# A change to a kernel

A Trainium2 kernel in raw Bass. Each change is traced through the code before it is run; then its result is given, and at the end why.

## The inputs

From the reference program:

~~~python
kernel_name = 'mk_flamingo_gated_d2_seqx_r8_9332f6'
~~~

The reference program's inputs, by name, type and shape:

~~~text
x: float32 [16, 128, 128]
ctx_512: float32 [16, 77, 64]
g_xattn: float32 [2]
g_ffn: float32 [2]
L0_xattn_Wq: float32 [128, 128]
L0_xattn_Wkv: float32 [256, 64]
L0_xattn_Wo: float32 [128, 128]
L0_ffn_gate_w: float32 [128, 8]
L0_ffn_w1: float32 [8, 128, 512]
L0_ffn_w2: float32 [8, 512, 128]
L1_xattn_Wq: float32 [128, 128]
L1_xattn_bq: float32 [128]
L1_xattn_Wk: float32 [64, 128]
L1_xattn_bk: float32 [128]
L1_xattn_Wv: float32 [64, 128]
L1_xattn_bv: float32 [128]
L1_xattn_Wo: float32 [128, 128]
L1_xattn_bo: float32 [128]
L1_ffn_Wr: float32 [8, 128]
L1_ffn_br: float32 [8]
L1_ffn_W1: float32 [8, 512, 128]
L1_ffn_b1: float32 [8, 512]
L1_ffn_W2: float32 [8, 128, 512]
L1_ffn_b2: float32 [8, 128]
L1_ffn_gamma: float32 [128]
L1_ffn_beta: float32 [128]
~~~

## The kernel

This version passes the check below. Parts that the changes do not touch are left out, as marked.

~~~python
from contextlib import ExitStack
import concourse.bass as bass
from concourse import mybir
F32 = mybir.dt.float32
I32 = mybir.dt.int32
U32 = mybir.dt.uint32
BF16 = mybir.dt.bfloat16
ALU = mybir.AluOpType
ACT = mybir.ActivationFunctionType
AX = mybir.AxisListType
P = 128
B = 16
D = 128
# ... lines 14 to 17 left out
HD = D // H
# ... lines 19 to 22 left out
SCALE = HD ** -0.5
# ... lines 24 to 26 left out
ROW = D + 1 + 8
NT = 39
UN = 4
G = 4
NC = 3
KC = 27
KS = 25
SL = 32
M = G * SL
# ... lines 36 to 41 left out
class Step:
    def __init__(self, c, i=None):
        self.c, self.i = c, i
    def back(self, n):
        return Step(self.c - n, self.i)
    def at(self, mult, add=0):
        v = self.c * mult + add
        return v if self.i is None else self.i * (UN * mult) + v
    def lap(self, n, mult, add=0):
        v = (self.c // n) * mult + add
        return v if self.i is None else self.i * (UN // n * mult) + v
    def slot(self, n):
        return self.c % n
class Stage:
    def __init__(self, sem, n, every=1, base=0):
        self.sem, self.n, self.every, self.base = sem, n, every, base
    def wait(self, eng, b, k=None):
        v = b.lap(self.every, self.n, self.base + (self.n if k is None else k))
        if not isinstance(v, int) or v > self.base:
            eng.wait_ge(self.sem, v)
class Ring:
# ... lines 63 to 67 left out
    def wait(self, eng, b):
        r = b.slot(UN)
        v = b.lap(UN, self.per, self.per + self.done[r])
        if not isinstance(v, int) or v > self.done[r]:
            eng.wait_ge(self.sems[r], v)
def pipeline(eng, n, lead, deep, step):
    for s in range(n + deep):
        step(Step(s))
def build(nc, a, out):
    ctx = ExitStack()
    with ctx:
        def sb(name, shape, dt=F32):
            return ctx.enter_context(nc.sbuf_tensor(name, shape, dt))
        def sem(name):
            return ctx.enter_context(nc.semaphore(name))
        x = sb("x", [P, B * D])
        xfa = sb("xfa", [P, B, ROW])
# ... lines 85 to 106 left out
        xn = [sb(f"xn{r}", [P, D]) for r in range(2)]
        xnT = sb("xnT", [P, T])
        stats = [sb(f"stats{r}", [P, 6]) for r in range(2)]
        mv = sb("mv", [P, UN, 2])
        rstd = sb("rstd", [P, 4, 2])
        mx = [sb(f"mx{r}", [P, H]) for r in range(2)]
# ... lines 113 to 119 stand in the diff
        oh = sb("oh", [P, 4, E])
        mb = sb("mb", [P, 2, E], BF16)
        cum = sb("cum", [P, E], BF16)
        gap = sb("gap", [P, B])
        gexp = sb("gexp", [P, B])
        gden = sb("gden", [P, B])
        w01 = sb("w01", [P, B * 2])
        w01g = sb("w01g", [P, B * 2])
        rk = sb("rk", [P, 2, E])
# ... lines 129 to 155 left out
        ob = [sb(f"ob{r}", [P, 2, D]) for r in range(UN)]
# ... lines 157 to 163 left out
        ident = sb("ident", [P, P])
# ... lines 165 to 167 left out
        less = sb("less", [P, G, SL], BF16)
        keep = sb("keep", [M, NC, G * HD])
        keep_v = sb("keep_v", [M, NC, G, G * HD])
        of_head = sb("of_head", [P, 7 * G])
        rows = sb("rows", [P, G, G])
        mask = sb("mask", [P, G])
        wide = sb("wide", [P, 512], BF16)
# ... lines 175 to 186 left out
        zero_row = sb("zero_row", [P, ROW])
        g_in = sb("g_in", [P, 4])
        tg = sb("tg", [P, 4])
# ... lines 190 to 210 left out
        banks = ctx.enter_context(nc.psum_tensor("banks", [P, 8 * 512], F32))
        bank = [banks[:, 512 * i:512 * (i + 1)] for i in range(8)]
        xg_dram = nc.dram_tensor("xg_rows", [E * REGION, ROW], F32, kind="Internal").ap()
        o_dram = [nc.dram_tensor(f"o_rows{l}", [NPAIR + NT * P, D], F32, kind="Internal").ap() for l in range(2)]
        ld = {k: sem("ld_" + k) for k in
              ("x0", "x1", "x2", "x3", "ctx", "w0", "g0", "w1", "wa1", "wa2", "wb1", "wb2", "bias")}
# ... lines 217 to 223 stand in the diff
        def tell(eng, name):
            eng.sem_inc(told[name], 1)
        def hear(eng, name):
            eng.wait_ge(told[name], 1)
        def say(ins, name):
            ins.then_inc(told[name], 1)
        counts = {e: 0 for e in own}
        def linker(eng, name):
            def link(ins):
                counts[name] += 1
                ins.then_inc(own[name], 1)
                eng.wait_ge(own[name], counts[name])
            return link
# ... lines 237 to 249 stand in the diff
        l_nrm, l_gam, l_res = sem("l_nrm"), sem("l_gam"), sem("l_res")
        l_store, l_bet = sem("l_store"), sem("l_bet")
        def rings(name, per, n):
            sems = [sem(f"{name}{r}") for r in range(UN)]
            return [Ring(sems, per, l * n) for l in range(2)]
        s_xg = rings("s_xg", 16, NT)
        s_os = rings("s_os", 16, NT)
        s_ob = rings("s_ob", 32, B)[0]
# ... lines 258 to 263 left out
        def seq(b):
            return slice(b.c * D, (b.c + 1) * D)
        def live(b):
            return 0 <= b.c < B
        def steps(step, more=lambda s: None):
            for s in range(B + 2):
                step(Step(s))
# ... lines 271 to 280 left out
        def live_pair(b):
            return b.c % 2 == 1 and live(b)
        def chosen(s):
            if s.c >= B:
                return THIRD if s.c == B else None
            return s.back(6) if live_pair(s.back(6)) else None
        def placed(s):
            if s.c > B:
                return THIRD
            return s.back(7) if live_pair(s.back(7)) else None
        LAST, PRIOR, THIRD, FOURTH = Step(B - 1), Step(B - 3), Step(B - 5), Step(B - 7)
        LOGITS, COUNT = 2 * T, 2 * T + 2 * E
# ... lines 293 to 312 left out
        def _(sp):
# ... lines 314 to 336 left out
            def attention():
                S = layers[1]
                for c in range(B):
                    s = Step(c)
                    S["cmb"].wait(sp, s.back(UN))
                    for k in range(2):
                        sp.dma_start(ob[s.slot(UN)][:, k, :], o_dram[0][k * NTOK + c * T:k * NTOK + (c + 1) * T, :])\
                            .then_inc(s_ob[s.slot(UN)], 16)
            def load_tiles(l):
# ... lines 346 to 351 left out
                def tile(t):
# ... lines 353 to 358 left out
                    sp.dma_start(xg[t.slot(UN)][:, :], xg_dram[bass.ds(r, P), :]).then_inc(s_xg[l][t.slot(UN)], 16)
# ... lines 360 to 362 left out
            for e in range(E):
                sp.dma_start(xg_dram[e * REGION:e * REGION + P, :], zero_row[:, :]).then_inc(s_zero, 16)
# ... lines 365 to 369 left out
            layers[1]["ex"].wait(sp, Step(B - 1))
# ... lines 371 to 388 left out
        def _(pool):
            link = linker(pool, "pool")
            def fill(out_, pattern, base, mult, keep=ALU.not_equal, value=1.0):
                link(pool.affine_select(out=out_, in_=out_, compare_op=keep, fill=value, base=base,
                                        pattern=pattern, channel_multiplier=mult))
            def iota(out_, pattern, base, mult):
                pool.iota(out_, pattern=pattern, base=base, channel_multiplier=mult,
                          allow_small_or_imprecise_dtypes=True).then_inc(own["pool"], 1)
                counts["pool"] += 1
            link(pool.memset(wide[:, :], 1.0))
            tell(pool, "wide")
            link(pool.memset(ident[:, :], 0.0))
            fill(ident[:, :], [[-1, P]], 0, 1)
            tell(pool, "ident")
            link(pool.memset(rows[:, :, :], 1.0))
            fill(rows[:, :, :], [[-HD, G], [-32, G]], 0, 1, ALU.is_ge, 0.0)
            fill(rows[:, :, :], [[HD, G], [32, G]], HD - 1, -1, ALU.is_ge, 0.0)
            link(pool.memset(zero_row[:, :], 0.0))
            tell(pool, "rows")
            link(pool.memset(keep[:, :, :], 1.0))
            for lo, hi, first in ((0, 1, 0), (1, NC, KC - KS)):
                part_ = keep[:, lo:hi, :].rearrange("p c (j d) -> p c j d", j=G)
                fill(part_, [[0, hi - lo], [-SL, G], [0, HD]], -first, 1, ALU.is_ge, 0.0)
                fill(part_, [[0, hi - lo], [SL, G], [0, HD]], KC - 1, -1, ALU.is_ge, 0.0)
            link(pool.tensor_copy(keep_v[:, :, :, :], keep[:, :, :].unsqueeze(2).to_broadcast([M, NC, G, G * HD])))
            link(pool.memset(kz[:, :, :, :].rearrange("p b c (j k) -> p (b c j) k", j=G)[:, :, KC:SL], 0.0))
            tell(pool, "keep")
            link(pool.memset(mhalf[:, :], -0.5))
            link(pool.tensor_copy(identb[:, :], ident[:, :]))
            pair = ident[:, :].rearrange("p (g a j) -> p g a j", g=G, a=8)
# ... lines 419 to 421 left out
            link(pool.tensor_tensor(four, pair[:, :, 0, :], pair[:, :, 1, :], ALU.add))
            link(pool.tensor_tensor(two, four[:, 0:2, :], four[:, 2:4, :], ALU.add))
            link(pool.tensor_tensor(one, two[:, 0, :], two[:, 1, :], ALU.add))
            link(pool.memset(less[:, :, :], 0.0))
            link(pool.tensor_scalar(less[:, :, 0:KC], one.unsqueeze(2).to_broadcast([P, G, KC]), -1.0, None, ALU.mult))
            for r in range(2):
                link(pool.memset(mxp[r][:, :], 0.0))
            tell(pool, "less")
            def constants():
# ... lines 431 to 447 left out
                link(pool.tensor_copy(xfa[:, :, D], tok[:, :]))
                tell(pool, "consts")
            def rsqrt(stage_, b, out_, tmp, var, exp_):
                apart(pool)
                pool.tensor_scalar(tmp, var, EPS, None, ALU.add).then_inc(stage_.sem, 1)
                stage_.wait(pool, b, 1)
                pool.tensor_tensor(out_, tmp, exp_, ALU.pow).then_inc(stage_.sem, 1)
            def attention(l):
                S = layers[l]
                def scatter(b, j, ks=(0, 1)):
                    at = b.c - 1 + j
                    for k in ks:
                        pool.indirect_dma_start(
                            out=xg_dram, in_=xfa[:, at, :], in_offset=None,
                            out_offset=bass.IndirectOffsetOnAxis(ap=slots[:, at, k:k + 1], axis=0),
                        ).then_inc(s_sc[b.c // 2 % 2], 16)
                def counted(b):
                    cu = S["cu"]
                    S["rk"].wait(pool, b)
                    pool.tensor_tensor(cum[:, :], cum[:, :], mb[:, 0, :], ALU.add).then_inc(cu.sem, 1)
                    cu.wait(pool, b, 1)
                    pool.tensor_tensor(cum[:, :], cum[:, :], mb[:, 1, :], ALU.add).then_inc(cu.sem, 1)
                def placed_rows(b):
                    S["f4"].wait(pool, b)
                    S["f2"].wait(pool, b)
# ... lines 473 to 492 stand in the diff
                        two = mv[:, s.slot(UN):s.slot(UN) + 2, :]
                        S["ln1"].wait(pool, of)
                        S["xn"].wait(pool, s.back(1))
                        rsqrt(rs, of, r_, eps_, two[:, :, 1], mhalf[:, 0:2])
                        rs.wait(pool, of, 2)
                        pool.tensor_tensor(q_, two[:, :, 0], r_, ALU.mult).then_inc(rs.sem, 1)
                        rs.wait(pool, of, 3)
                        pool.tensor_scalar(nq, q_, -1.0, None, ALU.mult).then_inc(rs.sem, 1)
                    if placed(s):
                        counted(placed(s))
                    for b, js in ((b8, (0,)), (b9, (1,))):
                        if live_pair(b) and s.c < B:
# ... lines 505 to 522 left out
            def scatter_tiles(l):
                S = layers[l]
                def tile(t):
# ... lines 526 to 528 left out
                    pool.indirect_dma_start(
                        out=o_dram[l], in_=o_sb[t.slot(UN)][:, :], in_offset=None,
                        out_offset=bass.IndirectOffsetOnAxis(ap=ids[t.slot(UN)][:, :], axis=0),
                    ).then_inc(s_os[l][t.slot(UN)], 16)
# ... lines 533 to 543 left out
            def finish(b):
                pool.wait_ge(l_nrm, b + 1)
                pool.tensor_tensor(nrm[:, b, :], nrm[:, b, :], gam[:, :], ALU.mult).then_inc(l_gam, 1)
                if b not in L_ADDS:
                    pool.wait_ge(l_gam, b + 1)
                    pool.tensor_tensor(res[:, b, :], nrm[:, b, :], x[:, b * D:(b + 1) * D], ALU.add).then_inc(l_res, 1)
            pool.wait_ge(l_bet, 1)
            for n, (lo, hi) in enumerate(L_GROUPS):
                eps_, r_ = (lrs[:, k, lo:hi] for k in range(2))
                pool.wait_ge(l_mv, hi)
                pool.tensor_scalar(eps_, lmv[:, lo:hi, 1], EPS, None, ALU.add).then_inc(l_rs, 1)
# ... lines 555 to 561 left out
        def _(pe):
# ... lines 563 to 565 left out
            def tr(out_, in_, n, idn=ident):
                return pe.transpose(out_, in_, idn[0:n, 0:n])
            def unread(o, n):
                for _ in range(n):
                    mm(o, wide[:, 0:P], wide[:, 0:o.shape[1]])
# ... lines 571 to 573 left out
            def vals(l, b, o):
                cols = wv[l][:, :].rearrange("p (g j d) -> p g j d", g=G, j=G)
                for c in range(NC):
                    rows32 = ctxT[:, b * KL + c * KS:b * KL + c * KS + SL]
                    for j in range(G):
                        ins = mm(o[SL * j:SL * (j + 1), c * G * HD:(c + 1) * G * HD], rows32, cols[:, :, j, :])
# ... lines 580 to 582 left out
            def both_hear(*names):
                for n in names:
                    hear(pe, n)
            def set_up():
                hear(pe, "wide")
                unread(bank[1][:, :], 10)
                hear(pe, "ident")
# ... lines 590 to 625 left out
            def attention(l):
# ... lines 627 to 634 left out
                def upper_scores(b):
# ... lines 636 to 639 left out
                    if l == 1 and b.c == 0:
                        hear(pe, "gate1S")
# ... lines 642 to 648 left out
                def scores(b):
                    S["mx"].wait(pe, b)
                    S["qe"].wait(pe, Step(min(b.c + 1, B - 1)))
                    for c in range(NC):
                        for g in range(G):
                            rows32 = slice(32 * g, 32 * g + 32)
                            mm(score_bank(g)[0:M, c * T:(c + 1) * T], kz[rows32, b.c, c, :],
                               q_s[b.slot(2)][rows32, :], c == 0, False)
                def turn_max(b):
                    S["mp"].wait(pe, b)
                    if l == 0 and b.c == 0:
                        hear(pe, "less")
                    tr(bank[3][:, W:W + T // 2].bitcast(BF16), mxp[b.slot(2)][:, :], P, identb)\
                        .then_inc(S["mt"].sem, 1)
                def less_max(b):
                    S["mtc"].wait(pe, b)
                    for g in (2, 3, 0, 1):
                        rows32 = slice(32 * g, 32 * g + 32)
                        mm(score_bank(g)[0:M, 0:NC * T], less[rows32, :, :],
# ... lines 668 to 675 left out
                def values(b, o):
                    for c in range(NC):
                        for g in range(G):
                            ins = mm(o[32 * g:32 * g + 32, 0:T], v_s[:, b.c, c, 32 * g:32 * g + 32],
                                     probs[b.slot(2)][g][:, c * T:(c + 1) * T], c == 0, c == NC - 1)
                    ins.then_inc(S["pv"].sem, 1)
                def more_values(s):
                    if late_batch(s.c) is not None:
                        if late_batch(s.c) == VE:
                            hear(pe, "kzd0_2")
                        pe.wait_ge(v_kept, late_batch(s.c))
                        if chosen(s):
                            S["f3"].wait(pe, chosen(s), 1)
                        if placed(s):
                            S["f4"].wait(pe, placed(s), 1)
                        vals(0, late_batch(s.c), bank[7][:, 288:])
                def weights(b):
                    for c in range(NC):
                        for g in range(G):
                            ins = mm(bank[6][32 * g:32 * g + 32, T:2 * T], keep[:, c, :],
                                     probs[b.slot(2)][g][:, c * T:(c + 1) * T], c == 0, c == NC - 1)
                    ins.then_inc(S["pv"].sem, 1)
                def logits(b, o):
                    if b.c == 1:
                        pe.wait_ge(ld["g0"], 16 * 3)
                    S["c2"].wait(pe, b)
                    S["f3"].wait(pe, b.back(2), 1)
                    for j in range(2):
                        ins = mm(o[:, LOGITS + E * j:LOGITS + E * (j + 1)], xfT[:, j * P:(j + 1) * P], gate[l][:, :])
                    ins.then_inc(S["lg"].sem, 1)
# ... lines 706 to 711 left out
                def turn_rows(b, o):
                    S["f2"].wait(pe, b)
                    for j in range(2):
                        ins = tr(o[:, j * P:(j + 1) * P], xfa[:, b.c - 1 + j, 0:D], P)
                    ins.then_inc(S["t2"].sem, 1)
                def ranks(b, s):
                    S["f3"].wait(pe, b, 7)
                    S["cu"].wait(pe, b.back(2))
                    S["f4"].wait(pe, b.back(2), 1)
                    if live_pair(s.back(5)):
                        S["c2"].wait(pe, s.back(5))
                    if l == 0 and b.c == 1:
                        hear(pe, "consts")
# ... lines 725 to 729 left out
                    mm(r1, onesb[:, :], cum[:, :], False, True).then_inc(S["rk"].sem, 1)
                def step(s):
                    b1, b2, b3, b4, b5 = (s.back(n) for n in (1, 2, 3, 4, 5))
                    if live(b2):
                        if b2.c == 0:
                            upper_scores(b2)
                        lower_scores(b2)
# ... lines 737 to 747 stand in the diff
                        logits(THIRD, bank[7])
                    if live(b2):
                        turn_max(b2)
                        scores(b2)
                        less_max(b2)
                    if live(s):
                        S["xn"].wait(pe, s)
                        tr(bank[4][:, NC * T:NC * T + P], xn[s.slot(2)][:, :], P).then_inc(S["t1"].sem, 1)
                    if live(b3):
                        project(b3)
                    if live_pair(b5) and s.c < B:
                        if placed(s):
                            S["f4"].wait(pe, placed(s), 1)
# ... lines 761 to 765 left out
                    if live_pair(b4):
                        if l == 0:
                            pe.wait_ge(v_kept, min(s.c + 1, B))
                        if chosen(s):
                            S["f3"].wait(pe, chosen(s), 1)
                        if placed(s):
                            S["f4"].wait(pe, placed(s), 1)
                        turn_rows(b4, bank[7])
                    if live(b1) and b1.c > 0:
                        upper_scores(b1)
                def tail():
                    weighted(LAST)
                    weights(LAST)
# ... lines 779 to 781 left out
                    if l == 0:
                        pe.wait_ge(ld["w1"], 16 * len(LATE))
                        tr(bank[1][:, 0:E], wr_nat[:, :], E)
                        say(tr(bank[1][:, E:E + FC * E], b1_in[:, :], FC * E), "gate1")
# ... lines 786 to 792 left out
                    ranks(PRIOR, Step(B - 1))
# ... lines 794 to 801 left out
                    ranks(LAST, Step(B - 1))
# ... lines 803 to 805 left out
                    if l == 0:
                        S["f4"].wait(pe, LAST, 1)
# ... lines 808 to 815 left out
            def experts(l):
                S = layers[l]
                e_reg = [pe.alloc_register(f"expert{l}_{k}") for k in range(UN)]
                def load_expert(t):
                    apart(pe)
                    pe.reg_load(e_reg[t.slot(UN)], r_exp[0:1, bass.ds(t.at(1), 1)])
                def expert_of(t):
                    return pe.snap(e_reg[t.slot(UN)], min_val=0, max_val=(E - 1) * F)
                def step(s):
                    t1, t2 = s.back(1), s.back(2)
                    if tile_live(s):
                        s_xg[l].wait(pe, s)
                        S["xtc"].wait(pe, s.back(1))
                        tr(bank[0][:, 0:P], xg[s.slot(UN)][:, 0:D], P).then_inc(S["xt"].sem, 1)
                        load_expert(s)
                    if tile_live(t1):
                        S["xtc"].wait(pe, t1)
                        S["act"].wait(pe, t1.back(2))
                        bk = bank[1 + t1.slot(2)]
                        S["wc"].wait(pe, t1)
                        for c in range(FC):
                            ins = mm(bk[:, c * P:(c + 1) * P], w1s[t1.slot(2)][:, c * P:(c + 1) * P],
                                     xgT[t1.slot(2)][:, :])
                        ins.then_inc(S["m1"].sem, 1)
                    if tile_live(t2):
                        S["oc"].wait(pe, t2.back(2))
                        if l == 0 and t2.c == 0:
                            pe.wait_ge(v_kept, B + 4)
                        bk, e2 = bank[5 + t2.slot(2)], expert_of(t2)
                        for c in range(FC):
                            S["act"].wait(pe, t2, c + 1)
                            ins = mm(bk[:, 0:D], hidT[t2.slot(2)][:, c * P:(c + 1) * P],
# ... lines 848 to 851 left out
            for l in range(2):
# ... lines 853 to 857 left out
                hear(pe, f"tiles{l}")
                if l == 0:
                    for g in range(3):
                        hear(pe, f"kza1_{g}")
# ... lines 862 to 864 left out
                if l == 0:
                    for b in range(8):
                        vals(1, b, bank[3 + b // 4][:, b % 4 * NC * G * HD:])
                    S["oc"].wait(pe, Step(NT - 1))
                    unread(bank[0][:, :], 30)
        @block.scalar
        def _(act):
# ... lines 872 to 874 left out
            def masked(l, g, js, src, half=""):
                hear(act, f"k{l}_{g}{half}")
                r = k_rows(g)
                for j in js:
                    dst, n = k_of(r, j)
                    link(act.activation(dst, windows(src[:, :], n), ACT.Identity,
                                        scale=mask[:, j:j + 1], bias=zero_row[:, 0:1]))
                tell(act, f"kza{l}_{g}")
            def set_up():
                for g in range(3):
                    hear(act, f"ctxT{g}")
# ... lines 886 to 888 left out
                say(act.activation(tg[:, :], g_in[:, :], ACT.Tanh), "tg")
                hear(act, "rows")
                hear(act, "mask")
                masked(0, 0, (0, 1), bank[5], "a")
            def more(l):
                def first(s):
                    if s == 0:
                        hear(act, "woT")
                        say(copy(wo[0][:, :], bank[3][:, 0:P]), "woS")
# ... lines 898 to 904 left out
            def attention(l):
                S = layers[l]
                def exps(b, g, n):
                    S["st"].wait(act, b, n)
                    act.activation(probs[b.slot(2)][g][:, :], bank[(4, 5, 0, 1)[g]][0:M, 0:NC * T], ACT.Exp)\
                        .then_inc(S["ex"].sem, 1)
                def normed(s):
                    S["rs1"].wait(act, Step(s.c | 1))
                    S["t1"].wait(act, s.back(2))
                    r = s.slot(2)
                    act.activation(xn[r][:, :], x[:, seq(s)], ACT.Identity, scale=rstd[:, 1, r:r + 1],
                                   bias=rstd[:, 3, r:r + 1]).then_inc(S["xn"].sem, 1)
                def copied(b, o):
                    S["lg"].wait(act, b.back(2))
# ... lines 919 to 924 stand in the diff
                        S["q"].wait(act, b1)
                        S["st"].wait(act, b3)
                        if l == 0:
                            ins = act.activation(q_s[b1.slot(2)][:, :], bank[5][:, NC * T:NC * T + P], ACT.Copy, scale=SCALE)
                        else:
                            ins = act.activation(q_s[b1.slot(2)][:, :], bank[5][:, NC * T:NC * T + P], ACT.Identity,
                                                 scale=SCALE, bias=bqs[:, :])
                        ins.then_inc(S["qe"].sem, 1)
                    if live(s) and s.c != 1:
                        normed(s)
                    if live(b2):
# ... lines 936 to 941 stand in the diff
                        if live(s):
                            S["t1"].wait(act, s)
                        exps(b2, 0, 3)
                        exps(b2, 1, 4)
                    if live(s):
                        S["t1"].wait(act, s)
                        S["q"].wait(act, b1)
                        copy(xnT[:, :], bank[4][:, NC * T:NC * T + P]).then_inc(S["c1"].sem, 1)
                    if live_pair(b4):
                        S["t2"].wait(act, b4)
                        copied(b4, bank[7])
                def tail():
# ... lines 954 to 958 left out
                    S["t2"].wait(act, LAST)
                    copied(LAST, bank[6])
                    if l == 0:
                        masked(1, 1, range(G), bank[4])
                        masked(1, 2, range(G), bank[0])
                        hear(act, "gate1")
                        copy(gate[1][:, :], bank[1][:, 0:E])
                        say(copy(b1_cols[:, :], bank[1][:, E:E + FC * E]), "gate1S")
# ... lines 967 to 969 left out
                    hear(act, f"gap{l}")
                    say(act.activation(gexp[:, :], gap[:, :], ACT.Exp), f"gexp{l}")
                    if l == 0:
                        act.activation(preload[:, 0:1], zero_row[:, 0:1], ACT.Gelu_apprx_tanh)
                return step, tail
            def experts(l):
# ... lines 976 to 978 left out
                def step(s):
                    if tile_live(s):
                        S["xt"].wait(act, s)
                        S["m1"].wait(act, s.back(2))
                        copy(xgT[s.slot(2)][:, :], bank[0][:, 0:P]).then_inc(S["xtc"].sem, 1)
                    t = s.back(1)
                    if tile_live(t):
                        S["m1"].wait(act, t)
                        S["m2"].wait(act, t.back(2))
                        bk, hid = bank[1 + t.slot(2)], hidT[t.slot(2)]
                        if l == 0:
                            act.activation(hid[:, :], bk[:, :], func).then_inc(S["act"].sem, FC)
                        else:
                            act.reg_load(c_reg[t.slot(UN)], r_col[0:1, bass.ds(t.at(1), 1)])
                            e4 = act.snap(c_reg[t.slot(UN)], min_val=0, max_val=(E - 1) * FC)
                            for c in range(FC):
                                act.activation(hid[:, c * P:(c + 1) * P], bk[:, c * P:(c + 1) * P], func,
                                               bias=b1_cols[:, bass.ds(e4 + c, 1)]).then_inc(S["act"].sem, 1)
                return step
            set_up()
# ... lines 999 to 1004 stand in the diff
                if l == 1:
                    hear(act, "cols")
                    hear(act, "gate1S")
                pipeline(act, NT, 8, 1, experts(l))
                if l == 0:
                    act.activation(preload[:, 1:2], zero_row[:, 0:1], ACT.Exp)
            for n, (lo, hi) in enumerate(L_GROUPS):
                act.wait_ge(l_nq, n + 1)
                for b in range(lo, hi):
                    act.activation(nrm[:, b, :], mix[:, b, :], ACT.Identity, scale=lrs[:, 1, b:b + 1],
                                   bias=lrs[:, 3, b:b + 1]).then_inc(l_nrm, 1)
        @block.vector
        def _(_dve):
# ... lines 1018 to 1023 left out
            def masked(g, js, src, half=""):
                hear(dve, f"k0_{g}{half}")
                r = k_rows(g)
                for j in js:
                    dst, n = k_of(r, j)
                    link(dve.tensor_scalar(dst, windows(src[:, :], n), mask[:, j:j + 1], None, ALU.mult))
                tell(dve, f"kzd0_{g}")
            def values_kept(b, src):
                dve.tensor_tensor(v_s[:, b, :, :].rearrange("p c (g j d) -> p (c g) j d", g=G, j=G),
                                  src[:, 0:NC * G * HD].rearrange("p (q d) -> p q d", d=HD).unsqueeze(2)
                                  .to_broadcast([M, NC * G, G, HD]),
                                  keep_v[:, :, :, :].rearrange("p c g (j d) -> p (c g) j d", j=G), ALU.mult)\
                    .then_inc(v_kept, 1)
            def set_up():
# ... lines 1038 to 1041 left out
                tell(dve, "ones")
                hear(dve, "wT")
# ... lines 1044 to 1046 left out
                tell(dve, "w")
                hear(dve, "rows")
                link(dve.tensor_reduce(mask[:, :], rows[:, :, :], AX.X, ALU.max))
                tell(dve, "mask")
            def more(l):
                def first(s):
                    if s == 0:
                        masked(0, (2, 3), bank[0], "d")
                        hear(dve, "keep")
# ... lines 1056 to 1066 left out
            def late():
                link(dve.tensor_copy(bo_3[0:1, :], bo_in[0:1, :]))
                for p in (slice(32, 33), slice(64, 65)):
                    link(dve.tensor_copy(bo_hi[p, 0, :], bo_in[p, :]))
                    link(dve.tensor_tensor(bo_res[p, :], bo_in[p, :], bo_hi[p, 0, :], ALU.subtract))
                    if p.start == 32:
                        link(dve.tensor_copy(bo_3[p, :], bo_res[p, :]))
                    else:
                        link(dve.tensor_copy(bo_hi[p, 1, :], bo_res[p, :]))
                        link(dve.tensor_tensor(bo_3[p, :], bo_res[p, :], bo_hi[p, 1, :], ALU.subtract))
                link(dve.tensor_scalar(bqs[:, :], bq[:, :], SCALE, None, ALU.mult))
                link(dve.tensor_scalar(gam[:, :], gam[:, :], tg[:, 3:4], None, ALU.mult))
                link(dve.tensor_scalar(bet[:, :], bet[:, :], tg[:, 3:4], None, ALU.mult))
                tell(dve, "late")
            def norm_stats(stage_, b, src, st_, mv_, k0):
                apart(dve)
                dve.bn_stats(st_, src).then_inc(stage_.sem, 1)
                stage_.wait(dve, b, k0 + 1)
                apart(dve)
                dve.bn_aggr(mv_, st_).then_inc(stage_.sem, 1)
            def attention(l):
                S = layers[l]
# ... lines 1089 to 1101 stand in the diff
                    S["rs1"].wait(dve, Step((n.c | 1) - UN))
                    norm_stats(S["ln1"], n, x[:, seq(n)], stats[n.slot(2)][:, :], mv[:, n.slot(UN), :], 0)
                def maxima(b):
                    r = b.slot(2)
                    S["mp"].wait(dve, b.back(2))
                    for n, g in enumerate((2, 0)):
                        S["sc"].wait(dve, b, 2 * n + 2)
# ... lines 1109 to 1116 left out
                    if l == 0 and b.c == 0:
                        hear(dve, "less")
                    dve.tensor_copy(hi, m).then_inc(S["mp"].sem, 1)
                    S["mp"].wait(dve, b, 1)
                    dve.tensor_tensor(by_group(mxp[r], G), m, hi, ALU.subtract).then_inc(S["mp"].sem, 1)
                def read_logits(b, o):
                    f3, raw = S["f3"], o[:, LOGITS:LOGITS + 2 * E].rearrange("p (j e) -> p j e", j=2)
                    S["lg"].wait(dve, b)
                    if l == 0:
                        dve.tensor_copy(lg[:, :, :], raw).then_inc(f3.sem, 1)
                    else:
                        dve.tensor_tensor(lg[:, :, :], raw, bc3(br[:, :], 2), ALU.add).then_inc(f3.sem, 1)
                def choose(b):
                    f3, first = S["f3"], b.c - 1
                    taken_ = xfa[:, first:first + 2, D + 1:D + 3].bitcast(U32)
                    if l == 0 and b.c == 1:
                        hear(dve, "consts")
                    f3.wait(dve, b, 1)
                    for j in range(2):
                        dve.max(top[:, first + j, :], lg[:, j, :]).then_inc(f3.sem, 1)
                    f3.wait(dve, b, 3)
                    for j in range(2):
                        dve.max_index(xfa[:, first + j, D + 1:D + 9].bitcast(U32), top[:, first + j, :], lg[:, j, :])\
                            .then_inc(f3.sem, 1)
                    f3.wait(dve, b, 5)
                    S["f4"].wait(dve, b.back(2))
                    ohv = oh[:, :, :].rearrange("p (j k) e -> p j k e", k=2)
                    dve.tensor_tensor(ohv, iota8[:, :].unsqueeze(1).unsqueeze(1).to_broadcast([P, 2, 2, E]),
                                      taken_.unsqueeze(3).to_broadcast([P, 2, 2, E]), ALU.is_equal).then_inc(f3.sem, 1)
                    f3.wait(dve, b, 6)
                    S["cu"].wait(dve, b.back(2))
                    dve.tensor_tensor(mb[:, :, :], ohv[:, :, 0, :], ohv[:, :, 1, :], ALU.add).then_inc(f3.sem, 1)
                def read_ranks(b):
                    S["rk"].wait(dve, b)
                    dve.tensor_tensor(rk[:, :, :], bank[7][:, 272:288].rearrange("p (j e) -> p j e", j=2),
                                      bc3(regoff[:, :], 2), ALU.add).then_inc(S["f4"].sem, 1)
                def place(b):
                    f4, c = S["f4"], b.c
                    f4.wait(dve, b, 1)
                    dve.tensor_tensor(pick[:, :, :].rearrange("p (j k) e -> p k j e", k=2),
                                      oh[:, :, :].rearrange("p (j k) e -> p k j e", k=2),
                                      rk[:, :, :].unsqueeze(1).to_broadcast([P, 2, 2, E]), ALU.mult)\
                        .then_inc(f4.sem, 1)
                    f4.wait(dve, b, 2)
                    with nc.allow_low_precision(reason="row numbers, exact in float32 and int32"):
                        dve.tensor_reduce(slots[:, c - 1:c + 1, :].rearrange("p j k -> p (j k)"), pick[:, :, :],
                                          AX.X, ALU.add).then_inc(f4.sem, 1)
                def divided(b, o):
# ... lines 1165 to 1170 left out
                    dve.tensor_tensor(ons[:, :], o[:, 0:T], den[:, :], ALU.mult).then_inc(rc.sem, 1)
                def residual(b):
                    S["wo"].wait(dve, b)
                    dve.scalar_tensor_tensor(x[:, seq(b)], bank[6][:, 2 * T:3 * T], tg[:, l:l + 1], x[:, seq(b)],
                                             ALU.mult, ALU.add).then_inc(S["x2"].sem, 1)
                def row_stats(b):
# ... lines 1177 to 1182 stand in the diff
                        f1.wait(dve, b, j + 1)
                        dve.bn_aggr(fmv[:, j, :], fstats[:, j, :]).then_inc(f1.sem, 1)
                def step(s):
                    b2, b3 = s.back(2), s.back(3)
                    if s.c == 0:
                        stats_of(s)
                        stats_of(Step(1))
                    if live(b2):
                        maxima(b2)
                    if live(b3):
                        S["pv"].wait(dve, b3)
                        divided(b3, bank[6])
                    if placed(s):
                        if chosen(s):
                            S["lg"].wait(dve, chosen(s))
# ... lines 1198 to 1203 left out
                    if l == 0 and late_batch(s.c - 1) is not None:
                        dve.wait_ge(v_made, late_batch(s.c - 1) + 1)
                        if live_pair(s.back(5)):
                            S["c2"].wait(dve, s.back(5))
                        values_kept(late_batch(s.c - 1), bank[7][:, 288:])
                    if live(Step(s.c + 2)):
                        stats_of(Step(s.c + 2))
                    if live(b3):
                        if l == 0 and b3.c == 0:
                            hear(dve, "tg")
                        residual(b3)
                    if live_pair(b3):
                        row_stats(b3)
# ... lines 1217 to 1223 stand in the diff
                def tail():
                    divided(LAST, bank[5])
                    S["lg"].wait(dve, PRIOR)
                    read_logits(PRIOR, bank[7])
                    residual(LAST)
                    row_stats(LAST)
# ... lines 1230 to 1238 left out
            def route(l):
                tt, ts = dve.tensor_tensor, dve.tensor_scalar
                def total(out_, in_):
                    link(dve.tensor_reduce(out_, in_, AX.X, ALU.add))
                hear(dve, f"count{l}")
# ... lines 1244 to 1246 left out
                link(tt(cmp8[:, :, :], bc3(tE[:, :], E), lt8[:, :, :], ALU.mult))
                total(cE[:, :], cmp8[:, :, :])
                link(dve.scalar_tensor_tensor(dA[:, :], tE[:, :], float(-P), region7[:, :], ALU.mult, ALU.add))
                link(tt(dB[:, :], region7[:, :], nE[:, :], ALU.subtract))
                link(tt(dB[:, 0:E - 1], dB[:, 0:E - 1], nE[:, 1:E], ALU.add))
                link(tt(t8a[:, :, :], inner(iotat[:, :], E), bc3(cE[:, :], NT), ALU.is_ge))
                link(tt(t8b[:, :, :], t8a[:, :, :], bc3(dA[:, :], NT), ALU.mult))
                total(t_up[:, :], t8b[:, :, :])
                link(tt(t8b[:, :, :], t8a[:, :, :], bc3(dB[:, :], NT), ALU.mult))
                total(t_end[:, :], t8b[:, :, :])
                link(tt(t_up[:, :], t_up[:, :], first_row[:, :], ALU.add))
                link(dve.scalar_tensor_tensor(t_row[:, :], t_end[:, :], nE[:, 0:1], t_up[:, :], ALU.add, ALU.min))
                link(dve.tensor_copy(r_row[:, :], t_row[:, :]))
                tell(dve, f"rowsT{l}")
                total(t_e[:, :], t8a[:, :, :])
                link(ts(t_ec[:, :], t_e[:, :], float(E - 1), None, ALU.min))
                link(ts(r_exp[:, :], t_ec[:, :], float(F), None, ALU.mult))
                link(dve.scalar_tensor_tensor(t_valid[:, :], t_row[:, :], iotap[:, :], t_up[:, :], ALU.add, ALU.is_ge))
                link(tt(t_alt[:, :], t_valid[:, :], altbase[:, :], ALU.mult))
                link(tt(t_alt[:, :], altbase[:, :], t_alt[:, :], ALU.subtract))
                tell(dve, f"tiles{l}")
                if l == 1:
                    link(ts(r_col[:, :], t_ec[:, :], float(FC), None, ALU.mult))
                    tell(dve, "cols")
            def gate_gaps(l):
                link(dve.tensor_tensor(gap[:, :], top[:, :, 1], top[:, :, 0], ALU.subtract))
                tell(dve, f"gap{l}")
            def gate_weights(l):
                tt, ts = dve.tensor_tensor, dve.tensor_scalar
                hear(dve, f"gexp{l}")
                wv_ = w01[:, :].rearrange("p (b k) -> p b k", k=2)
                link(ts(gden[:, :], gexp[:, :], 1.0, None, ALU.add))
                link(dve.reciprocal(wv_[:, :, 0], gden[:, :]))
                link(tt(wv_[:, :, 1], wv_[:, :, 0], gexp[:, :], ALU.mult))
            def experts(l):
                S = layers[l]
                w_reg = [dve.alloc_register(f"w_expert{l}_{k}") for k in range(UN)]
                def step(s):
                    if tile_live(s):
                        dve.reg_load(w_reg[s.slot(UN)], r_exp[0:1, bass.ds(s.at(1), 1)])
                        e = dve.snap(w_reg[s.slot(UN)], min_val=0, max_val=(E - 1) * F)
                        S["m1"].wait(dve, s.back(2))
                        apart(dve)
                        dve.tensor_copy(w1s[s.slot(2)][:, :], wa1[:, bass.ds(e, F)]).then_inc(S["wc"].sem, 1)
                    t = s.back(1)
                    if tile_live(t):
                        r, idt = t.slot(UN), S["id"]
# ... lines 1294 to 1297 left out
                        dve.tensor_scalar(idf[:, 0:1], xg[r][:, D + 1:D + 2].bitcast(U32), t_e[:, one], float(NTOK),
                                          ALU.not_equal, ALU.mult).then_inc(idt.sem, 1)
                        idt.wait(dve, t, 1)
                        dve.tensor_tensor(idf[:, 1:2], idf[:, 0:1], xg[r][:, D:D + 1], ALU.add).then_inc(idt.sem, 1)
                        idt.wait(dve, t, 2)
                        dve.tensor_scalar(ids[r][:, :], idf[:, 1:2], t_valid[:, one], t_alt[:, one],
                                          ALU.mult, ALU.add).then_inc(idt.sem, 1)
                    t = s.back(2)
                    if tile_live(t):
# ... lines 1307 to 1309 left out
                        o, src = o_sb[t.slot(UN)][:, :], bank[5 + t.slot(2)][:, 0:D]
                        if l == 0:
                            ins = dve.tensor_copy(o, src)
                        else:
                            e = dve.snap(w_reg[t.slot(UN)], min_val=0, max_val=(E - 1) * F)
                            ins = dve.tensor_tensor(o, src, b2_rows[:, bass.ds(e, D)], ALU.add)
                        ins.then_inc(S["oc"].sem, 1)
                    if l == 0 and 2 <= s.c < 6:
                        kept_from((s.c + 10,), bank[7][:, (s.c - 2) * NC * G * HD:], B + 4 + s.c - 2)
                    if s.c == 6:
                        gate_weights(l)
                    if l == 0 and s.c == 8:
                        dve.wait_ge(ld["w1"], 16 * len(LATE))
# ... lines 1323 to 1328 stand in the diff
                link(dve.memset(cum[:, :], 0.0))
                step, tail = attention(l)
                steps(step, more(l))
                tail()
                S = layers[l]
                S["f4"].wait(dve, LAST)
                route(l)
# ... lines 1336 to 1340 left out
                else:
                    dve.wait_ge(ld["bias"], 16)
# ... lines 1343 to 1347 left out
                else:
                    xv = x[:, :].rearrange("p (b d) -> p b d", b=B)
                    link(dve.tensor_tensor(xv, xv, bet[:, :].unsqueeze(1).to_broadcast([P, B, D]), ALU.add))
                    dve.sem_inc(l_bet, 1)
            def shift(n):
                lo, hi = L_GROUPS[n]
                dve.wait_ge(l_rs, 2 * n + 2)
                dve.scalar_tensor_tensor(lrs[:, 3, lo:hi], lmv[:, lo:hi, 0], -1.0, lrs[:, 1, lo:hi],
                                         ALU.mult, ALU.mult).then_inc(l_nq, 1)
            def add(b):
                dve.wait_ge(l_gam, b + 1)
                dve.tensor_tensor(res[:, b, :], nrm[:, b, :], x[:, b * D:(b + 1) * D], ALU.add).then_inc(l_add, 1)
            for b in range(B + 1):
                if b < B:
                    dve.wait_ge(l_row[[b < hi for lo, hi in L_LOADS].index(True)], 32)
                    dve.scalar_tensor_tensor(mix[:, b, :], obx[:, 0, b, :], w01[:, 2 * b:2 * b + 1],
                                             xfa[:, b, 0:D], ALU.mult, ALU.add).then_inc(l_sum, 1)
# ... lines 1365 to 1367 left out
                if b < B:
                    dve.wait_ge(l_sum, 3 * b + 1)
                    dve.scalar_tensor_tensor(mix[:, b, :], obx[:, 1, b, :], w01[:, 2 * b + 1:2 * b + 2],
                                             mix[:, b, :], ALU.mult, ALU.add).then_inc(l_sum, 1)
# ... lines 1372 to 1376 left out
                for c in L_ADDS:
                    hi = [h for l_, h in L_GROUPS if c < h][0]
                    if b == min(hi + 5 + c % 2, B):
                        add(c)
# ... lines 1381 to 1399 left out
~~~

## The check

Each version is built for the chip and then run in the instruction-level simulator with its race detector on. The run must end, and the outputs must be finite and agree with the reference within bounds. A version can fail by a data race, a semaphore race, a deadlock, NaN or inf, wrong values, a read of memory that it has not written, or a refusal by the build. The simulator fills memory that was never written with NaN and refuses most reads of bytes that still belong to an earlier tile.

## Change 1, to the kernel above

~~~diff
--- before.py
+++ after.py
@@ -113,7 +113,7 @@
         mxp = [sb(f"mxp{r}", [P, P], BF16) for r in range(2)]
         fstats = sb("fstats", [P, 2, 6])
         fmv = sb("fmv", [P, 2, 2])
-        frs = sb("frs", [P, 2, 2])
+        frs = sb("frs", [P, 2, 4])
         xfT = sb("xfT", [P, 2 * T])
         lg = sb("lg", [P, 2, E])
         top = sb("top", [P, B, 8])
@@ -217,7 +217,7 @@
         const = sem("const")
         own = {e: sem("own_" + e) for e in ("pool", "dve", "act", "pe")}
         told = {k: sem("m_" + k) for k in
-                ("wide", "ident", "rows", "keep", "less", "consts", "tg", "wT", "w", "mask", "ones", "woT", "woS", "late", "gate1", "gate1S", "cols",
+                ("wide", "ident", "rows", "keep", "less", "consts", "tg", "wT", "w", "mask", "ones", "woT", "woS", "late", "w01g", "gate1", "gate1S", "cols",
                  "k0_0a", "k0_0d") + tuple(f"{k}{g}" for k in ("ctxT", "ctxS") for g in range(3)) + tuple(
                     f"{k}{l}_{g}" for l in range(2) for k, n in (("k", 3), ("kzd", 3), ("kza", 3))
                     for g in range(n)) + tuple(f"{k}{l}" for l in range(2) for k in ("count", "rowsT", "tiles", "gap", "gexp"))}
@@ -237,13 +237,14 @@
         ONE = dict(cmb=2, ln1=2, xn=1, t1=1, c1=1, q=1, qe=1, sc=4, mx=2, mp=2, mt=1, mtc=1, st=4, ex=4,
                    pv=2, rc=2, wo=1, x2=1,
                    xt=1, xtc=1, id=3, wc=1, m1=1, act=FC, m2=1, oc=1)
-        PAIR = dict(rs1=4, f1=4, rs2=2, f2=2, t2=1, c2=1, lg=1, f3=7, rk=1, f4=3, cu=2)
+        PAIR = dict(rs1=4, f1=4, rs2=4, f2=2, t2=1, c2=1, lg=1, f3=7, rk=1, f4=3, cu=2)
         both = {k: sem(f"s_{k}") for k in ONE | PAIR}
         per_tile = ("xt", "xtc", "id", "wc", "m1", "act", "m2", "oc")
         layers = [
             {k: Stage(both[k], n, 1, l * n * (NT if k in per_tile else 0 if k == "cmb" else B)) for k, n in ONE.items()}
             | {k: Stage(both[k], n, 2, l * n * (B // 2 - (k == "cu"))) for k, n in PAIR.items()}
             for l in range(2)]
+        s_scaled = sem("s_scaled")
         l_row = [sem(f"l_row{g}") for g in range(len(L_LOADS))]
         l_sum, l_mv, l_rs = sem("l_sum"), sem("l_mv"), sem("l_rs")
         l_nq, l_add = sem("l_nq"), sem("l_add")
@@ -473,20 +474,24 @@
                 def deviations(b):
                     S["f1"].wait(pool, b)
                     rsqrt(S["rs2"], b, frs[:, :, 1], frs[:, :, 0], fmv[:, :, 1], mhalf[:, 0:2])
+                    S["rs2"].wait(pool, b, 2)
+                    pool.tensor_tensor(frs[:, :, 2], fmv[:, :, 0], frs[:, :, 1], ALU.mult).then_inc(S["rs2"].sem, 1)
+                    S["rs2"].wait(pool, b, 3)
+                    pool.tensor_scalar(frs[:, :, 3], frs[:, :, 2], -1.0, None, ALU.mult).then_inc(S["rs2"].sem, 1)
                 def step(s):
                     b4, b8, b9 = (s.back(n) for n in (4, 8, 9))
                     if live_pair(b4):
                         deviations(b4)
-                    if live_pair(b4) and b4.c < B - 3:
-                        S["rs2"].wait(pool, b4)
-                        for j in range(2):
-                            pool.tensor_scalar(xfa[:, b4.c - 1 + j, 0:D], x[:, seq(b4.back(1 - j))], fmv[:, j, 0:1],
-                                               frs[:, j, 1:2], ALU.subtract, ALU.mult).then_inc(S["f2"].sem, 1)
                     if s.c == B:
                         placed_rows(FOURTH.back(2))
                         scatter(FOURTH.back(2), 1)
                     if s.c == B + 1:
                         scatter(FOURTH, 1)
+                    if l == 1 and UN <= s.c + 3 < B:
+                        n = Step(s.c + 3)
+                        pool.wait_ge(s_scaled, n.c - UN + 1)
+                        pool.tensor_tensor(x[:, seq(n)], ob[n.slot(UN)][:, 0, :], x[:, seq(n)], ALU.add)\
+                            .then_inc(S["cmb"].sem, 1)
                     if live(s) and s.c % 2 == 0:
                         rs, of = S["rs1"], Step(s.c + 1)
                         eps_, r_, q_, nq = (rstd[:, k, :] for k in range(4))
@@ -737,11 +742,11 @@
                     if live(b3):
                         weighted(b3)
                         values(b3, bank[6])
+                    if live(b3):
+                        weights(b3)
                     if live(b1):
                         S["c1"].wait(pe, b1)
                         mm(bank[5][:, NC * T:NC * T + P], wq[l][:, :], xnT[:, :]).then_inc(S["q"].sem, 1)
-                    if live(b3):
-                        weights(b3)
                     if placed(s):
                         ranks(placed(s), s)
                     if s.c == B:
@@ -919,6 +924,12 @@
                     copy(xfT[:, :], o[:, 0:2 * P]).then_inc(S["c2"].sem, 1)
                 def step(s):
                     b1, b2, b3, b4 = (s.back(n) for n in (1, 2, 3, 4))
+                    if l == 1 and UN <= s.c + 3 < B:
+                        n = Step(s.c + 3)
+                        s_ob.wait(act, n)
+                        rows0 = ob[n.slot(UN)][:, 0, :]
+                        act.activation(rows0, rows0, ACT.Identity, scale=w01g[:, 2 * n.c:2 * n.c + 1],
+                                       bias=zero_row[:, 0:1]).then_inc(s_scaled, 1)
                     if live(s) and s.c == 1:
                         normed(s)
                     if live(b1):
@@ -936,6 +947,11 @@
                         S["mt"].wait(act, b2)
                         S["st"].wait(act, b3)
                         copy(mxs[:, :], bank[3][:, W:W + T // 2].bitcast(BF16)).then_inc(S["mtc"].sem, 1)
+                        if live_pair(b4) and b4.c < B - 3:
+                            S["rs2"].wait(act, b4)
+                            for j in range(2):
+                                act.activation(xfa[:, b4.c - 1 + j, 0:D], x[:, seq(b4.back(1 - j))], ACT.Identity,
+                                               scale=frs[:, j, 1:2], bias=frs[:, j, 3:4]).then_inc(S["f2"].sem, 1)
                         S["pv"].wait(act, b2.back(2))
                         exps(b2, 2, 1)
                         exps(b2, 3, 2)
@@ -999,6 +1015,7 @@
             for l in range(2):
                 if l == 1:
                     hear(act, "late")
+                    hear(act, "w01g")
                 step, tail = attention(l)
                 steps(step, more(l))
                 tail()
@@ -1089,13 +1106,13 @@
                 def stats_of(n):
                     if l == 1:
                         cm = S["cmb"]
-                        s_ob.wait(dve, n)
-                        for k in range(2):
-                            if k:
-                                cm.wait(dve, n, 1)
-                            dve.scalar_tensor_tensor(x[:, seq(n)], ob[n.slot(UN)][:, k, :],
-                                                     w01g[:, 2 * n.c + k:2 * n.c + k + 1], x[:, seq(n)],
-                                                     ALU.mult, ALU.add).then_inc(cm.sem, 1)
+                        if n.c < UN:
+                            s_ob.wait(dve, n)
+                            dve.scalar_tensor_tensor(x[:, seq(n)], ob[n.slot(UN)][:, 0, :], w01g[:, 2 * n.c:2 * n.c + 1],
+                                                     x[:, seq(n)], ALU.mult, ALU.add).then_inc(cm.sem, 1)
+                        cm.wait(dve, n, 1)
+                        dve.scalar_tensor_tensor(x[:, seq(n)], ob[n.slot(UN)][:, 1, :], w01g[:, 2 * n.c + 1:2 * n.c + 2],
+                                                 x[:, seq(n)], ALU.mult, ALU.add).then_inc(cm.sem, 1)
                         cm.wait(dve, n, 2)
                     elif n.c % 4 == 0:
                         dve.wait_ge(ld[f"x{n.c // 4}"], 16)
@@ -1177,6 +1194,7 @@
                     f1 = S["f1"]
                     S["x2"].wait(dve, b)
                     S["f2"].wait(dve, b.back(2))
+                    S["rs2"].wait(dve, b.back(2))
                     for j in range(2):
                         dve.bn_stats(fstats[:, j, :], x[:, seq(b.back(1 - j))]).then_inc(f1.sem, 1)
                     for j in range(2):
@@ -1217,7 +1235,7 @@
                     if chosen(s):
                         choose(chosen(s))
                 def normalised(b):
-                    S["rs2"].wait(dve, b)
+                    S["rs2"].wait(dve, b, 2)
                     for j in range(2):
                         dve.tensor_scalar(xfa[:, b.c - 1 + j, 0:D], x[:, seq(b.back(1 - j))], fmv[:, j, 0:1],
                                           frs[:, j, 1:2], ALU.subtract, ALU.mult).then_inc(S["f2"].sem, 1)
@@ -1323,6 +1341,7 @@
                         late()
                     if l == 0 and s.c == 10:
                         link(dve.tensor_scalar(w01g[:, :], w01[:, :], tg[:, 2:3], None, ALU.mult))
+                        tell(dve, "w01g")
                 return step
             set_up()
             for l in range(2):
~~~

### Trace

**Step 1. Hunks in order.**
- `frs` grows from `[P, 2, 2]` to `[P, 2, 4]`.
- `told` gains "w01g".
- `rs2` goes from 2 to 4 per pair, and a new semaphore `s_scaled` appears.
- Pool `deviations`: two more ops write `frs[:, :, 2]` and `frs[:, :, 3]`.
- Pool `step`: the `f2` writes of `xfa` leave. In layer 1, for n = s+3 in 4..15, pool adds `ob[slot][:, 0, :]` to `x` and increments `cmb`.
- PE `step`: `weights(b3)` moves ahead of the `wq` matmul.
- Act `step` top: scales `ob[..., 0, :]` in place by `w01g` and increments `s_scaled`.
- Act, under `live(b2)`: writes `xfa` rows and increments `f2`.
- Act at layer 1 hears "w01g".
- DVE `stats_of`: the k=0 half stays only for n < 4; the k=1 half stays for all n.
- DVE `row_stats` waits `rs2` in full; `normalised` waits `rs2` at 2.
- DVE `experts` tells "w01g".

**Step 2. Space and `rs2` counts.** `frs` adds 16 bytes a partition. `rsqrt` gives increments 1 and 2, then come 3 and 4, so each pair gives 4. The base for layer 1 is 1*4*8 = 32, which matches 8 pairs. Pair b.c=1 has lap 0: pool waits 2, then 3. Pair 13 has lap 6: waits 26, 27, full 28. Only pool increments `rs2`, and each op waits on the one before it. The tail call for pair 15 is in left-out lines.

**Step 3. Can `frs` or `fmv` be overwritten while read?** `row_stats(b)` waits `f2(b-2)` and `rs2(b-2)` at 4 before writing `fmv`, so both the new pool read of `fmv[:, :, 0]` and the act reads of `frs` are finished. Pool's `deviations(b)` writes `frs` only after `f1(b)`, which follows that `f2` wait on DVE. `normalised` reads `frs` column 1 and `fmv`, both ready at count 2. `S["rs2"].wait(dve, b.back(2))` closes the `fmv` question.

**Step 4. The rows on act.** The formula is x*rstd + (-mean*rstd), equal to the old one. Scale and bias are `[P,1]` pointers `frs[:, j, 1:2]` and `frs[:, j, 3:4]`. At s=5, b4=1: rows 0 and 1. At s=15, b4=11: rows 10 and 11, with b2=13 live. Pairs 13 and 15 belong to `normalised`. Increments of `f2` per pair: 2. Residual writes of `x` reach act through `x2`, `f1`, then `rs2`. Does the wait close a cycle? Act at step s needs pool's `deviations(s-4)`, which needs DVE `row_stats` from step s-1. DVE reaches that without act's step s. No cycle.

**Step 5. PE reorder.** `weights(b3)` writes `bank[6][.., T:2*T]` from `probs` and `keep`, already waited for by `weighted(b3)`/`values` as far as the printed lines go. The `wq` matmul writes bank 5 after `c1(b1)`. The two share no operand, and in `step` `pv` is still 2 per batch, values first. Nothing changes but the time.

**Step 6. `w01g`.** DVE writes it with `link` in layer 0's experts at s=10, then `tell`. Act hears it before its layer 1 attention, after its own layer 0 experts. The scale pointer `w01g[:, 2*n.c:2*n.c+1]` is written before its first read on act.

**Step 7. Data path of the moved add.** The DMA fills `ob[slot]`; act waits `s_ob(n)`, scales in place, `s_scaled` goes to n-3; pool waits `s_scaled >= n.c - UN + 1`: n=4 waits 1, n=15 waits 12. Pool adds to `x[:, seq(n)]` and increments `cmb`. DVE then waits `cm.wait(dve, n, 1)` and adds the k=1 row. Pool reads SBUF only. The value is (o0*w) + x, then + o1*w1, as before.

**Step 8. Who increments `cmb`, and in what order?** The `cmb` stage has base 0 and n=2, so in layer 1 the wait `cm.wait(dve, n, 1)` is 2n+1 and `cm.wait(dve, n, 2)` is 2n+2. These numbers mean something only if all increments for batch n-1 come before the first for batch n. Formerly DVE made them all. Now pool makes the first for n >= 4 and DVE the rest.

By hand: DVE step 0 does `stats_of` for 0, 1 and then 2; step 1 does 3. After batches 0 and 1, `cmb` is 4. Pool at s=1 handles n=4. Its only wait is `s_scaled >= 1`. Act gives that at the top of its step 1, after `s_ob` for n=4. The SP load for c=4 waits `cmb(0)`, value 2. Act's step 0 needed `rs1(1)`, which needs `ln1(1)`, so `stats_of(1)`. Nothing on this chain needs `stats_of(2)` or `stats_of(3)`. Pool may therefore raise `cmb` from 4 to 5 before DVE's first increment for batch 2. DVE's wait for 5 in batch 2 is then met by pool's increment for batch 4.

**Step 9. Does a later wait on pool restore the order?** Middle trip, s=5, n=8. Pool first does `deviations(1)`, waiting `f1(1)`: DVE did `row_stats(1)` at its step 4, after `stats_of(6)`. `stats_of(7)` is in DVE step 5. Act at the top of step 5 has passed step 4: `mt(2)` and the `st` counts, which rest on DVE's `maxima(2)` at step 4, earlier still. The load for n=8 waits `cmb` 10, batch 4. Pool's count for 8 is hence unordered with DVE's k=1 increment for 7. DVE's wait `cm.wait(dve, 7, 2)`, value 16, can be met by pool's increment for 8 while DVE's own second add to `x` of 7 is unfinished; `bn_stats` would then read it. Last trip, s=12, n=15: pool's waits reach at most `stats_of(13)` or earlier, and `stats_of(14)` is in DVE step 12. The same gap stands.

**Step 10. Size of the hole.** Typical timing may hide it, since a DMA has roughly 2 µs of fixed cost by the Trainium skill's DMA page, and DVE's small adds are quick. The values would then come out right. SP's slot-reuse wait on `cmb` depends on the same mixed count. Yet a threshold wait that an increment of either of two unsynchronised engines can meet is exactly what a race detector looks for.

**Step 11. Weighing.** The `frs`, `rs2`, `f2`, `w01g` and PE changes close. The act/pool/DVE chain has no cycle. What remains is `cmb`, incremented by pool with only `s_scaled` waited for and by DVE, with no order between batch n-1's DVE increment and batch n's pool increment. Any data race on `x` or `ob` follows from that count. The forecast is a semaphore race on `cmb` in layer 1, first around batches 2 to 4.

Verdict before the run: it fails with a semaphore race (chance of passing: 8 in 100).

### Result

The version failed with a semaphore race.

~~~text
SemaphoreRace: Pool (I-1738) increments semaphore 172:s_cmb from 8 to 9 and is not ordered after DVE (I-12819)'s wait for it >= 5, which can be met by DVE (I-12817) (incremented it to 5) and also by this update: on hardware the wait may pass after either.
~~~

## Trying a fix

Step 8 found it: Pool's add for batch 4 takes `s_cmb` from 8 to 9 while nothing orders it after DVE's batch 2 wait for 5, which DVE's own increment should meet. The repair must count Pool's adds apart and leave `cmb` to DVE.

~~~diff
--- before.py
+++ after.py
@@ -246,4 +246,5 @@
             for l in range(2)]
         s_scaled = sem("s_scaled")
+        s_first = sem("s_first")
         l_row = [sem(f"l_row{g}") for g in range(len(L_LOADS))]
         l_sum, l_mv, l_rs = sem("l_sum"), sem("l_mv"), sem("l_rs")
@@ -492,5 +493,5 @@
                         pool.wait_ge(s_scaled, n.c - UN + 1)
                         pool.tensor_tensor(x[:, seq(n)], ob[n.slot(UN)][:, 0, :], x[:, seq(n)], ALU.add)\
-                            .then_inc(S["cmb"].sem, 1)
+                            .then_inc(s_first, 1)
                     if live(s) and s.c % 2 == 0:
                         rs, of = S["rs1"], Step(s.c + 1)
@@ -1111,7 +1112,9 @@
                             dve.scalar_tensor_tensor(x[:, seq(n)], ob[n.slot(UN)][:, 0, :], w01g[:, 2 * n.c:2 * n.c + 1],
                                                      x[:, seq(n)], ALU.mult, ALU.add).then_inc(cm.sem, 1)
-                        cm.wait(dve, n, 1)
+                            cm.wait(dve, n, 1)
+                        else:
+                            dve.wait_ge(s_first, n.c - UN + 1)
                         dve.scalar_tensor_tensor(x[:, seq(n)], ob[n.slot(UN)][:, 1, :], w01g[:, 2 * n.c + 1:2 * n.c + 2],
-                                                 x[:, seq(n)], ALU.mult, ALU.add).then_inc(cm.sem, 1)
+                                                 x[:, seq(n)], ALU.mult, ALU.add).then_inc(cm.sem, 1 if n.c < UN else 2)
                         cm.wait(dve, n, 2)
                     elif n.c % 4 == 0:
~~~

`s_first` is raised by Pool alone, once per batch from 4, and DVE waits for 1 to 12. DVE alone raises `cmb`, by 2 from batch 4, so every full count stays 2n+2 and still covers Pool's read of `ob` before SP reloads it. DVE step s needs Pool step s-1, which closes no cycle in the printed lines. The risks are one more semaphore and a fault in the moved `xfa` rows or left-out waits that the first one hid. Chance of passing: 82 in 100.

The patched version passed the check.

The run confirms that the patched version passes the whole check; it was not run on a chip. The patch cures the fault: DVE still waits for Pool's add, but on a count that Pool alone raises. Both moves, to Pool and to act, stay, and no overlap of the change is given up. No hunk was tested alone, so the PE reorder and the `xfa` rows on act are not proven separately. The try's "must" is too strict: a separate count is one repair, and the rule would also be met on one shared count if Pool's increment for batch n were ordered after DVE's increments for the batches before it. That other repair was not run, and whether its wait closes a cycle rests partly on left-out lines.

## Why change 1 failed

The rule is the message's: an update that could also meet a wait must be ordered after that wait, or after the updates that the wait counted. Before the change DVE made all `cmb` increments in its own order, which gave both for DVE's own waits. A chip could be harmed: DVE's second add to `x` could start before its first has landed, and the Trainium skill's VectorE page says queue order does not make such a read-after-write safe.

The trace in hindsight. The forecast was right, and for the right cause. Step 8 decided it: "Pool may therefore raise `cmb` from 4 to 5 before DVE's first increment for batch 2". The simulated run reached Pool's update later than that, in line with step 10's remark that typical timing may hide the hole.

Steps 2 to 4 and step 7 hold on the printed lines for their counts: `rs2` 26, 27, 28, `s_scaled` 1 to 12, and thresholds 2n+1 and 2n+2 in step 8. Step 9's later openings, around batches 7 and 14, are not what the message names; the patched version removes them too. Step 11 derives any race on `x` or `ob` from the same count, and no run reported one. Steps 2 and 5 rested partly on left-out lines.

To carry over. When part of a stage's work moves to another engine but keeps incrementing the same counting semaphore, look at each wait that an increment could help to meet although the wait does not count it. Check that the increment is ordered after that wait, or after the increments that the wait does count, since a threshold does not say which engine reached it.
